# A change to a kernel

A Trainium2 kernel in raw Bass for eight cores. Each change is traced through the code before it is run; then its result is given, and at the end why.

## The inputs

From the reference program:

~~~python
kernel_name = 'mk_seq_preln_d1_jaxref_2048_45414f'
def setup_inputs(seed: int = 0):
    np.random.seed(seed)
    _w = jnp.asarray
    def _L0_attn_setup():
        import jax, jax.numpy as jnp
        import numpy as np
        ROPE_THETA = 10000.0
        def rope(t, rot_dim):
            S = t.shape[-2]
            half = rot_dim // 2
            inv_freq = 1.0 / ROPE_THETA ** (jnp.arange(0, rot_dim, 2, dtype=jnp.float32) / rot_dim)
            freqs = jnp.arange(S, dtype=jnp.float32)[:, None] * inv_freq[None, :]
            freqs = jnp.repeat(freqs, 2, axis=-1)
            cos, sin = (jnp.cos(freqs), jnp.sin(freqs))
            t_rot, t_pass = (t[..., :rot_dim], t[..., rot_dim:])
            x = t_rot.reshape(*t_rot.shape[:-1], half, 2)
            rh = jnp.stack([-x[..., 1], x[..., 0]], axis=-1).reshape(t_rot.shape)
            t_rot = t_rot * cos + rh * sin
            return jnp.concatenate([t_rot, t_pass], axis=-1)
        def feature_map(x):
            norm = jnp.sqrt(jnp.sum(x * x, axis=-1, keepdims=True))
            return x / jnp.maximum(norm, 1e-12)
        key = jax.random.key(seed)
        kx, kwi, kwo = jax.random.split(key, 3)
        B, S, D = (8, 4096, 2048)
        scale = 0.02
        return {'X': jax.random.normal(kx, (B, S, D), dtype=jnp.float32), 'W_in': jax.random.normal(kwi, (3 * D, D), dtype=jnp.float32) * scale, 'b_in': jnp.zeros((3 * D,), dtype=jnp.float32), 'W_out': jax.random.normal(kwo, (D, D), dtype=jnp.float32) * scale, 'b_out': jnp.zeros((D,), dtype=jnp.float32)}
    _L0_attn_in = _L0_attn_setup()
    def _L0_ffn_setup():
        import jax, jax.numpy as jnp
        import numpy as np
        B, S, D, E, TOPK = (4, 2048, 2048, 8, 2)
        key = jax.random.key(seed)
        k1, k2, k3 = jax.random.split(key, 3)
        x = jax.random.normal(k1, (B, S, D), dtype=jnp.float32)
        gate_w = jax.random.normal(k2, (E, D), dtype=jnp.float32) * 0.02
        expert_w = jax.random.normal(k3, (E, D, D), dtype=jnp.float32) / np.sqrt(D)
        expert_b = jnp.zeros((E, D), dtype=jnp.float32)
        return {'x': x, 'gate_w': gate_w, 'expert_w': expert_w, 'expert_b': expert_b}
    _L0_ffn_in = _L0_ffn_setup()
    _d = {
        "L0_attn_X": _L0_attn_in["X"],
        "L0_attn_W_in": _L0_attn_in["W_in"],
        "L0_attn_b_in": _L0_attn_in["b_in"],
        "L0_attn_W_out": _L0_attn_in["W_out"],
        "L0_attn_b_out": _L0_attn_in["b_out"],
        "L0_ffn_gate_w": _L0_ffn_in["gate_w"],
        "L0_ffn_expert_w": _L0_ffn_in["expert_w"],
        "L0_ffn_expert_b": _L0_ffn_in["expert_b"],
    }
    _x0 = _d["L0_attn_X"]
    _d["L0_attn_X"] = jax.random.normal(jax.random.fold_in(jax.random.key(seed), 1), (4, 2048, 2048), dtype=_x0.dtype)
    del _x0
    return _d
~~~

## The kernel

This version passes the check below. Parts that the changes do not touch are left out, as marked.

~~~python
import numpy as np
import ml_dtypes
import concourse.bass as bass
import concourse.mybir as mybir
from concourse.bass_utils import run_bass_kernel_spmd
F32 = mybir.dt.float32
BF16 = mybir.dt.bfloat16
U32 = mybir.dt.uint32
I32 = mybir.dt.int32
U8 = mybir.dt.uint8
AF = mybir.ActivationFunctionType
ALU = mybir.AluOpType
AXX = mybir.AxisListType.X
N_CORES = 8
LN_EPS = 1.0e-5
NORM_EPS = 1.0e-12
D = 2048
T = 2048
TO = 1024
ND = 16
NE = 8
NTA = T // 128
NTO = TO // 128
CH = 512
NR = 10
NB = 5
LAG = 6
NPB = 8
NS = 23
WC = [416, 416, 416, 416, 384]
CO = [0, 416, 832, 1248, 1664]
NC = len(WC)
RS = 16 * 416 * 2
EARLY = [2, 5, 8, 11, 14, 17]
LATE = [7, 15, 17, 18, 19, 20, 21, 22]
CAST_FROM = [4, 6, 3, 3, 3]
CAST = [(c, e) for c in range(NC) for e in range(CAST_FROM[c], NE)]
PIECES = [(c, e, h) for c, e in CAST for h in range(2)]
NSTG = 4
NG = 4
KORD = [0, 4, 1, 5, 2, 6, 3, 7, 8, 9, 10, 11, 12, 13, 14, 15]
G_K, G_V, G_Q, G_O, G_E = 0, 64, 128, 160, 192
def buf(e):
    return (e + 4) % 8
def k_group(o_pos, c):
    return c * 8 + o_pos if o_pos < 8 else 32 + (o_pos - 8) * 4 + c
class Program:
    def __init__(self):
        self.nc = bass.Bass("TRN2", target_bir_lowering=False, dynamic_dma_scratch_size=4096)
    def sb(self, name, shape, dtype, offset):
        return self.nc.alloc_sbuf_tensor_at(name, shape, dtype, offset=offset)
    def declare(self):
        nc = self.nc
        def inp(name, shape, dt=F32):
            return nc.dram_tensor(name, shape, dt, kind="ExternalInput").ap()
        self.x_all = inp("x_all", [T, D])
        self.cosT = inp("cosT", [4, 128, 4, CH], BF16)
        self.sinT = inp("sinT", [4, 128, 4, CH], BF16)
        self.w_k = inp("w_k", [ND, 128, D])
        self.w_v = inp("w_v", [ND, 128, D])
# ... lines 61 to 65 left out
        self.e_w = [inp(f"e_w{c}", [NE, 128, ND * WC[c]]) for c in range(NC)]
        self.e_b = inp("e_b", [NE, D])
        self.y = nc.dram_tensor("y", [TO, D], F32, kind="ExternalOutput").ap()
        K = 1024
        B = (nc.sbuf_base + 63) // 64 * 64
# ... lines 71 to 77 left out
        self.wr = [sb(f"wr{i}", [128, ND, 128], BF16, B + (128 + 4 * i) * K) for i in range(NR)]
# ... lines 79 to 92 left out
        def slot(j):
            return B + (4 * j if j < 18 else 180 + 4 * (j - 18)) * K
# ... lines 95 to 97 left out
        E = B + 200 * K
        self.oh = sb("oh", [128, 2 * NTO, 128], BF16, E)
        self.stg = [sb(f"stg{i}", [128, 416], F32, E + 1664 * i) for i in range(NSTG)]
        Z = E + 1664 * NSTG
        GAP = B + 72 * K
# ... lines 103 to 106 left out
        EB = Z + 3 * 3328
# ... lines 108 to 110 left out
        def pack(o, end, items):
            for name, shape, dt in items:
                n = int(np.prod(shape[1:])) * (2 if dt == BF16 else 4)
                self.small[name] = sb(name, shape, dt, o)
                o += (n + 31) // 32 * 32
            assert o <= end, o - end
# ... lines 117 to 149 left out
        self.x1a = nc.dram_tensor("x1a", [NC - 1, TO, 416], F32).ap()
        self.x1b = nc.dram_tensor("x1b", [TO, 384], F32).ap()
        self.x2d = nc.dram_tensor("x2d", [TO, D], BF16).ap()
        self.yd = [nc.dram_tensor(f"yd{c}", [2 * TO, WC[c]], F32).ap() for c in range(NC)]
        self.e_wb = [nc.dram_tensor(f"e_wb{c}", [n, 128, ND * WC[c]], BF16).ap() for c, n in enumerate(NE - a for a in CAST_FROM)]
        self.ps = [nc.alloc_psum_tensor(f"ps{i}", [128, 512], F32) for i in range(NB)]
        self.ptr = [nc.alloc_psum_tensor(f"ptr{i}", [128, 512], F32) for i in range(2)]
        self.psm = nc.alloc_psum_tensor("psm", [128, 512], F32)
        def sem(n):
            return nc.alloc_semaphore(n)
        self.d_x = [sem(f"d_x{i}") for i in range(3)]
        self.d_tab = [sem(f"d_tab{i}") for i in range(2)]
        self.d_w = [sem(f"d_w{i}") for i in range(NR)]
# ... lines 163 to 168 left out
        self.d_xg = [sem(f"d_xg{i}") for i in range(NS)]
# ... lines 170 to 180 left out
        self.d_out = sem("d_out")
        for n in ("iota", "ident", "stat", "std", "nm", "xln", "tr", "tre", "mm", "kev", "rope",
                  "sq", "add", "ss", "nrm", "vp", "avec", "qev", "qr", "xi", "xev",
                  "stat2", "std2", "nm2", "xln2", "xln2b", "tr2", "tre2", "tre2b", "lg", "lgc", "msk", "pp", "rw", "oh", "hot", "ix",
                  "idx", "tab", "wid", "tr3", "trea", "treb", "dst", "yev",
                  "dif", "wgt", "hotg", "gx", "gs", "eh", "opr", "cmb", "fout", "foutp"):
            self.small["s_" + n] = sem("s_" + n)
    def S(self, n):
        return self.small["s_" + n]
    def x_slot(self, t):
        return t if t < 5 else (t - 5) % 3
    def x_read(self, t):
        if t < 3:
            return self.d_x[t], 16
        if t < 5:
            return self.d_xi[t - 3], 16
        return self.d_x[(t - 5) % 3], 16 * ((t - 5) // 3 + 2)
    def wbuf(self, i, c):
        return self.ring[:, RS * i:RS * i + ND * WC[c] * 2].bitcast(BF16)
    def ps_tr(self, i):
        return self.ptr[i][:, :].bitcast(BF16)
    def landed(self, c, e):
        return 16 * (5 + (1 if e < 4 else 0) + c * (2 if e < len(EARLY) else 1))
    def stage(self, n):
        return self.stg0[n % 8] if n < NS else self.stg[(n - NS) % NSTG]
    def stored(self, n):
        return self.d_y0[n % 8] if n < NS else self.d_y[(n - NS) % NSTG]
    def bank(self, n):
        if n < NS:
            return self.ps[(G_E + n) % NB]
        return [*self.ptr, self.psm, *self.ps][(n - NS) % 8]
    def bank_free(self, te, G):
        p = G - NB
        if p < 0:
            return
        if p < G_V:
            te.wait_ge(self.S("kev"), p + 1)
        elif p < G_Q:
            te.wait_ge(self.S("vp"), p - G_V + 1)
        elif p < G_O:
            te.wait_ge(self.S("qev"), p - G_Q + 1)
        elif p < G_E:
            te.wait_ge(self.S("xev"), p - G_O + 1)
        else:
            te.wait_ge(self.S("yev"), p - G_E + 1)
    def pe(self, te):
        S = self.S
        sm = self.small
        def transpose_tile(t):
            te.wait_ge(S("xln"), t + 1)
            for b in range(2):
                n = 2 * t + b
                if n >= 2:
                    te.wait_ge(S("tre"), n - 1)
                for i in range(8):
                    dc = b * 8 + i
                    tr = te.transpose(self.ps_tr(b)[:, i * 128:(i + 1) * 128],
                                      self.xln[t % 2][:, dc * 128:(dc + 1) * 128],
                                      sm["ident"][:, :])
                tr.then_inc(S("tr"), 1)
        def proj(G, seq, c):
            ps = self.ps[G % NB]
            te.wait_ge(self.d_w[seq % NR], 16 * (seq // NR + 1))
            self.bank_free(te, G)
            xh = self.xlnT[c // 2]
            lo = (c % 2) * CH
            for dc in range(ND):
                mm = te.matmul(ps[:, :], self.wr[seq % NR][:, dc, :], xh[:, dc, lo:lo + CH],
                               start=(dc == 0), stop=(dc == ND - 1))
            mm.then_inc(S("mm"), 1)
        te.wait_ge(S("ident"), 1)
        for t in range(4):
            transpose_tile(t)
        for c in range(4):
            te.wait_ge(S("tre"), 8 * (c + 1))
            for j in range(8):
                proj(k_group(j, c), j, c)
                if j % 2 == 1 and c < 3:
                    transpose_tile(4 * (c + 1) + j // 2)
        for j in range(8, 16):
            for c in range(4):
                proj(k_group(j, c), j, c)
        for o in range(16):
            for c in range(4):
                proj(G_V + o * 4 + c, 16 + o, c)
                if o == 0 and c in (1, 3):
                    for cc in (c - 1, c):
                        if cc == 0:
# ... lines 269 to 277 left out
        def o_group(i):
            t, q = i // 4, i % 4
            G = G_O + i
            ps = self.ps[G % NB]
            if i == 0:
                te.wait_ge(S("qr"), 8)
                te.wait_ge(S("qev"), 32)
            if t == 0:
                te.wait_ge(self.d_wo[q], 16)
            self.bank_free(te, G)
            for dc in range(ND):
                mm = te.matmul(ps[:, :], self.yT[:, dc, t * 128:(t + 1) * 128],
                               self.wo[q][:, dc, :], start=(dc == 0), stop=(dc == ND - 1))
            mm.then_inc(S("mm"), 1)
        def transpose2(t):
            te.wait_ge(S("xln2"), t + 1)
            for b in range(2):
                if t == NTO - 1 and b == 1:
                    te.wait_ge(S("xln2b"), 1)
                n = 2 * t + b
                if n >= 2:
                    te.wait_ge(S("tre2"), n - 1)
                for i in range(8):
                    dc = b * 8 + i
                    tr = te.transpose(self.ps_tr(b)[:, i * 128:(i + 1) * 128],
                                      self.xln2[t % 2][:, dc * 128:(dc + 1) * 128],
                                      sm["ident"][:, :])
                tr.then_inc(S("tr2"), 1)
        def logits(t):
            if t == 0:
                te.wait_ge(self.d_cst, 16)
            else:
                te.wait_ge(S("lgc"), t)
                te.wait_ge(S("rw"), t)
            te.wait_ge(S("tre2"), 2 * t + (1 if t == NTO - 1 else 2))
            if t == NTO - 1:
                te.wait_ge(S("tre2b"), 1)
            for dc in range(ND):
                mm = te.matmul(self.psm[:, 0:NE], self.x2T[:, dc, :],
                               sm["gw"][:, dc, :], start=(dc == 0), stop=(dc == ND - 1))
            mm.then_inc(S("lg"), 1)
        def prefix(t):
            te.wait_ge(S("msk"), t + 1)
            if t > 0:
                te.wait_ge(S("rw"), t)
            mm = te.matmul(self.psm[:, 16:16 + NE], sm["upper"][:, :], sm["mb"][:, t, :],
                           start=True, stop=(t == 0))
            if t > 0:
                mm = te.matmul(self.psm[:, 16:16 + NE], sm["oneb"][:, :], sm["sb"][:, t, :],
                               start=False, stop=True)
            if t == NTO - 1:
                mm = te.matmul(self.psm[:, 32:32 + NE], sm["oneb"][:, :], sm["sb"][:, NTO, :],
                               start=True, stop=True)
            mm.then_inc(S("pp"), 1)
        for i in range(32):
            o_group(i)
            t = i // 4
            if t >= 2 and i % 4 == 1:
                prefix(t - 2)
            if t >= 1 and i % 4 == 2:
                transpose2(t - 1)
            if t >= 1 and i % 4 == 3:
                logits(t - 1)
        prefix(6)
        transpose2(7)
        logits(7)
        prefix(7)
        te.wait_ge(S("oh"), NTO)
        te.wait_ge(S("hot"), 1)
        for i in range(2 * NTO):
            mm = te.matmul(self.psm[:, 64:64 + 3 * NS], self.oh[:, i, :],
                           sm["hot"][:, i, :, :].rearrange("p a b -> p (a b)"),
                           start=(i == 0), stop=(i == 2 * NTO - 1))
        mm.then_inc(S("ix"), 1)
        RV = bass.RuntimeValue
        at = [te.alloc_register(f"at{j}") for j in range(NS)]
# ... lines 354 to 356 left out
        def transpose3(j):
            te.wait_ge(self.d_xg[j], 16)
            for b in range(2):
                if j > 0:
                    te.wait_ge(S("trea" if b == 0 else "treb"), j)
                for i in range(8):
                    dc = b * 8 + i
                    tr = te.transpose(self.ps_tr(b)[:, i * 128:(i + 1) * 128],
                                      self.xg[j][:, dc * 128:(dc + 1) * 128],
                                      sm["ident"][:, :])
                tr.then_inc(S("tr3"), 1)
        def expert(c, j):
            W = WC[c]
            n = c * NS + j
            ps = self.bank(n)
            if j < 7 or j == 8:
# ... lines 373 to 375 left out
                else:
                    te.wait_ge(self.d_w[buf(e)], self.landed(c, e))
            if c == 0:
                te.wait_ge(S("trea"), j + 1)
# ... lines 380 to 402 left out
            te.matmul(ps[:, 0:W], sm["eh"][0:NE, j:j + 1].to_broadcast([NE, 128]), self.eb[c % 2][:, 0:W],
                      start=False, stop=True).then_inc(S("mm"), 1)
        def gates():
            te.wait_ge(S("hotg"), 1)
            for i in range(2 * NTO):
                mm = te.matmul(self.psm[:, 160:160 + 3 * NS], self.oh[:, i, :],
                               sm["hotg"][:, i, :, :].rearrange("p a b -> p (a b)"),
                               start=(i == 0), stop=(i == 2 * NTO - 1))
            mm.then_inc(S("gx"), 1)
        transpose3(0)
        transpose3(1)
# ... lines 414 to 420 left out
    def act(self, s):
        S = self.S
        sm = self.small
        def apply(t):
            s.wait_ge(S("nm"), t + 1)
            if t >= 2:
                s.wait_ge(S("tr"), 2 * (t - 1))
            s.activation(out=self.xln[t % 2][:, :], in_=self.xs[self.x_slot(t)][:, :], func=AF.Identity,
                         scale=sm["rstd"][:, t:t + 1], bias=sm["negm"][:, t:t + 1]).then_inc(S("xln"), 1)
        def root(t):
            s.wait_ge(S("stat"), t + 1)
            s.activation(out=sm["std"][:, t:t + 1], in_=sm["stat"][:, t, 1:2], func=AF.Sqrt,
                         bias=sm["eps"][:, 0:1]).then_inc(S("std"), 1)
        def untranspose(t):
            h, tt = t // NTO, t % NTO
            for b in range(2):
                s.wait_ge(S("tr"), 2 * t + b + 1)
                s.activation(out=self.xlnT[h][:, 8 * b:8 * b + 8, tt * 128:(tt + 1) * 128],
                             in_=self.ps_tr(b)[:, :].rearrange("p (a b) -> p a b", a=8),
                             func=AF.Copy).then_inc(S("tre"), 1)
        def k_out(o_pos, c):
            G = k_group(o_pos, c)
            o = KORD[o_pos]
            s.wait_ge(S("mm"), G + 1)
            s.activation(out=self.kT[:, o, c * CH:(c + 1) * CH], in_=self.ps[G % NB][:, :],
                         func=AF.Identity, bias=sm["bcol"][:, o:o + 1]).then_inc(S("kev"), 1)
# ... lines 447 to 465 left out
        def square(n):
            if n == 0:
                s.wait_ge(S("rope"), 16)
            if n >= 8:
                s.drain()
            if n >= 2:
                s.wait_ge(S("add"), n - 1)
            s.activation(out=self.sq[n % 2][:, :], in_=self.kT[:, KORD[n], :],
                         func=AF.Square).then_inc(S("sq"), 1)
# ... lines 475 to 487 left out
        for qi in range(16):
            o = KORD[qi]
            for c in range(2):
                G = G_Q + qi * 2 + c
                s.wait_ge(S("mm"), G + 1)
                if qi == 0:
                    s.wait_ge(S("avec"), 1)
# ... lines 495 to 504 left out
        def residual(t):
            if t == 0:
                s.wait_ge(S("opr"), 1)
            s.wait_ge(self.d_xi[t % 4], 16 * (t // 4 + 1 + (t % 4 < 2)))
            s.activation(out=self.x1[t % 4][:, :], in_=self.x1[t % 4][:, :], func=AF.Identity,
                         scale=sm["opr"][:, t:t + 1], bias=sm["negm"][:, t:t + 1]).then_inc(S("xi"), 1)
        def untranspose2(t):
            for b in range(1 if t == NTO - 1 else 2):
                s.wait_ge(S("tr2"), 2 * t + b + 1)
                if b == 0 and t >= 1:
                    s.wait_ge(S("lg"), t)
                s.activation(out=self.x2T[:, 8 * b:8 * b + 8, :],
                             in_=self.ps_tr(b)[:, :].rearrange("p (a b) -> p a b", a=8),
                             func=AF.Copy).then_inc(S("tre2"), 1)
# ... lines 519 to 534 left out
        def untranspose3(j):
            s.wait_ge(S("tr3"), 2 * j + 1)
            s.activation(out=self.xg[j][:, 0:1024], in_=self.ps_tr(0)[:, :],
                         func=AF.Copy).then_inc(S("trea"), 1)
        def y_out(c, j):
            n = c * NS + j
            s.wait_ge(S("mm"), G_E + n + 1)
            if 8 <= n < NS:
                s.wait_ge(self.stored(n), 16 * (n // 8))
# ... lines 544 to 549 left out
            s.activation(out=self.stage(n)[:, 0:WC[c]], in_=self.bank(n)[:, 0:WC[c]],
                         func=AF.Identity, scale=sm["gs"][:, j:j + 1]).then_inc(S("yev"), 1)
        s.wait_ge(S("mm"), G_E)
        def load0(e):
            s.wait_ge(self.d_pc[e], 32)
            s.dma_start(out=self.wbuf(buf(e), 0), in_=self.e_wb[0][NE - 1 - e]).then_inc(self.d_first[e], 16)
        load0(4)
        load0(5)
# ... lines 558 to 576 left out
    def dve(self, v):
        S = self.S
        sm = self.small
# ... lines 580 to 600 left out
        def stats(t):
            xs = self.xs[self.x_slot(t)]
            v.wait_ge(*self.x_read(t))
            v.drain()
            for c in range(4):
                v.bn_stats(out=sm["bn6"][:, 6 * c:6 * c + 6], in_=xs[:, c * 512:(c + 1) * 512])
            v.drain()
            v.bn_aggr(out=sm["stat"][:, t, :], in_=sm["bn6"][:, :]).then_inc(S("stat"), 1)
        def scales(t):
            v.wait_ge(S("std"), t + 1)
            v.reciprocal(out=sm["rstd"][:, t:t + 1], in_=sm["std"][:, t:t + 1])
            v.drain()
            v.scalar_tensor_tensor(out=sm["negm"][:, t:t + 1], in0=sm["stat"][:, t, 0:1], scalar=-1.0,
                                   in1=sm["rstd"][:, t:t + 1], op0=ALU.mult,
                                   op1=ALU.mult).then_inc(S("nm"), 1)
        def rotate(ev, od, out_ev, out_od, tc, ts):
            v.drain()
            v.tensor_mul(out=self.rt[0][:, :], in0=ev, in1=tc)
            v.tensor_mul(out=self.rt[1][:, :], in0=od, in1=ts)
            v.tensor_mul(out=self.rt[2][:, :], in0=od, in1=tc)
            v.tensor_mul(out=self.rt[3][:, :], in0=ev, in1=ts)
            v.drain()
            v.tensor_sub(out=out_ev, in0=self.rt[0][:, :], in1=self.rt[1][:, :])
            return v.tensor_add(out=out_od, in0=self.rt[2][:, :], in1=self.rt[3][:, :])
        def rope_k(c, i):
            v.wait_ge(S("kev"), c * 8 + 2 * i + 2)
            v.wait_ge(self.d_tab[c % 2], 32 * (c // 2 + 1))
            ev = self.kT[:, i, c * CH:(c + 1) * CH]
            od = self.kT[:, 4 + i, c * CH:(c + 1) * CH]
            rotate(ev, od, ev, od, self.tcos[c % 2][:, i, :], self.tsin[c % 2][:, i, :]).then_inc(S("rope"), 1)
# ... lines 631 to 652 left out
        def v_out(n):
            o, c = n // 4, n % 4
            G = G_V + n
            v.wait_ge(S("mm"), G + 1)
            v.scalar_tensor_tensor(out=self.pb[n % NPB][:, :], in0=self.ps[G % NB][:, :],
                                   scalar=sm["bcol"][:, 16 + o:17 + o],
                                   in1=self.kT[:, o, c * CH:(c + 1) * CH],
                                   op0=ALU.add, op1=ALU.mult).then_inc(S("vp"), 1)
        def v_sum(n):
            o, c = n // 4, n % 4
            if n < 4:
                v.wait_ge(S("nrm"), c + 1)
                v.tensor_scalar(out=self.acc[:, c * CH:(c + 1) * CH], in0=self.acc[:, c * CH:(c + 1) * CH],
                                scalar1=NORM_EPS, scalar2=None, op0=ALU.max)
                v.drain()
                v.reciprocal(out=self.acc[:, c * CH:(c + 1) * CH], in_=self.acc[:, c * CH:(c + 1) * CH])
            v.drain()
            v.scalar_tensor_tensor(out=self.junk[:, :], in0=self.pb[n % NPB][:, :], scalar=1.0,
                                   in1=self.acc[:, c * CH:(c + 1) * CH], op0=ALU.mult, op1=ALU.mult,
                                   accum_out=sm["apart"][:, o, c:c + 1])
# ... lines 673 to 695 left out
        def add_bias(t):
            if t == 0:
                v.wait_ge(self.d_bo, 16)
            v.wait_ge(S("xi"), t + 1)
            v.tensor_add(out=self.x1[t % 4][:, :], in0=self.x1[t % 4][:, :], in1=self.bo[:, :])
        def o_out(i):
            t, q = i // 4, i % 4
            G = G_O + i
            v.wait_ge(S("mm"), G + 1)
            v.scalar_tensor_tensor(out=self.x1[t % 4][:, q * 512:(q + 1) * 512], in0=self.ps[G % NB][:, :],
                                   scalar=1.0, in1=self.x1[t % 4][:, q * 512:(q + 1) * 512],
                                   op0=ALU.mult, op1=ALU.add).then_inc(S("xev"), 1)
        def stats2(t, c):
            v.drain()
            v.bn_stats(out=sm["bn6"][:, 6 * c:6 * c + 6], in_=self.x1[t % 4][:, c * 512:(c + 1) * 512])
        def moments2(t):
            v.drain()
            v.bn_aggr(out=sm["st2"][:, t, :], in_=sm["bn6"][:, :]).then_inc(S("stat2"), 1)
        def scales2(t):
            v.wait_ge(S("std2"), t + 1)
            v.reciprocal(out=sm["rstd2"][:, t:t + 1], in_=sm["std2"][:, t:t + 1])
            v.drain()
            v.scalar_tensor_tensor(out=sm["negm2"][:, t:t + 1], in0=sm["st2"][:, t, 0:1], scalar=-1.0,
                                   in1=sm["rstd2"][:, t:t + 1], op0=ALU.mult,
                                   op1=ALU.mult).then_inc(S("nm2"), 1)
        def choose(t):
            v.wait_ge(S("lg"), t + 1)
            v.tensor_copy(out=sm["logit"][:, t, :], in_=self.psm[:, 0:NE]).then_inc(S("lgc"), 1)
            v.drain()
            v.max(out=sm["top"][:, t, :], in_=sm["logit"][:, t, :])
            v.drain()
            v.max_index(out=sm["topi"][:, t, :], in_max=sm["top"][:, t, :], in_values=sm["logit"][:, t, :])
            v.drain()
            v.tensor_copy(out=sm["topf"][:, t, :], in_=sm["topi"][:, t, 0:2])
            v.drain()
            v.tensor_scalar(out=sm["m"][:, 2 * t, :], in0=sm["iota_e"][:, :], scalar1=sm["topf"][:, t, 0:1],
                            scalar2=None, op0=ALU.is_equal)
            v.tensor_scalar(out=sm["m"][:, 2 * t + 1, :], in0=sm["iota_e"][:, :], scalar1=sm["topf"][:, t, 1:2],
                            scalar2=None, op0=ALU.is_equal)
            v.drain()
            v.tensor_add(out=sm["mb"][:, t, :], in0=sm["m"][:, 2 * t, :], in1=sm["m"][:, 2 * t + 1, :])
            v.drain()
            v.tensor_add(out=sm["sb"][:, t + 1, :], in0=sm["sb"][:, t, :],
                         in1=sm["mb"][:, t, :]).then_inc(S("msk"), 1)
        def place(t):
            v.wait_ge(S("pp"), t + 1)
            v.scalar_tensor_tensor(out=sm["junk8"][:, 0, :], in0=self.psm[:, 16:16 + NE], scalar=1.0,
                                   in1=sm["m"][:, 2 * t, :], op0=ALU.mult, op1=ALU.mult,
                                   accum_out=sm["rank"][:, 2 * t:2 * t + 1])
            v.scalar_tensor_tensor(out=sm["junk8"][:, 1, :], in0=self.psm[:, 16:16 + NE], scalar=1.0,
                                   in1=sm["m"][:, 2 * t + 1, :], op0=ALU.mult, op1=ALU.mult,
                                   accum_out=sm["rank"][:, 2 * t + 1:2 * t + 2]).then_inc(S("rw"), 1)
            v.drain()
            v.tensor_tensor(out=sm["ge"][:, :, :],
                            in0=sm["rank"][:, 2 * t:2 * t + 2].unsqueeze(2).to_broadcast([128, 2, 7]),
                            in1=sm["thr"][:, 1:NE].unsqueeze(1).to_broadcast([128, 2, 7]), op=ALU.is_ge)
            v.drain()
            v.tensor_reduce(out=sm["hi"][:, 2 * t:2 * t + 2], in_=sm["ge"][:, :, :], axis=AXX, op=ALU.add)
            v.drain()
            v.scalar_tensor_tensor(out=sm["lo"][:, 2 * t:2 * t + 2], in0=sm["hi"][:, 2 * t:2 * t + 2], scalar=-128.0,
                                   in1=sm["rank"][:, 2 * t:2 * t + 2], op0=ALU.mult, op1=ALU.add)
            v.drain()
            for k in range(2):
                o = v.tensor_scalar(out=self.oh[:, 2 * t + k, :], in0=sm["iota_f"][:, :],
                                    scalar1=sm["lo"][:, 2 * t + k:2 * t + k + 1], scalar2=None,
                                    op0=ALU.is_equal)
            o.then_inc(S("oh"), 1)
        add_bias(0)
        for t in range(NTO):
            v.drain()
            for q in range(4):
                o_out(4 * t + q)
                if q > 0:
                    stats2(t, q - 1)
                if q == 2 and t >= 2:
                    place(t - 2)
            stats2(t, 3)
            moments2(t)
            if t + 1 < NTO:
                add_bias(t + 1)
            scales2(t)
            if t == NTO - 1:
                v.drain()
                v.wait_ge(self.d_sx[t % 2], 16 * (t // 2))
                v.tensor_scalar(out=self.xln2[t % 2][:, 1024:D], in0=self.x1[t % 4][:, 1024:D],
                                scalar1=sm["rstd2"][:, t:t + 1], scalar2=sm["negm2"][:, t:t + 1],
                                op0=ALU.mult, op1=ALU.add).then_inc(S("xln2b"), 1)
            if t >= 1:
                choose(t - 1)
        place(6)
        v.wait_ge(S("tr2"), 2 * NTO)
        v.wait_ge(S("lg"), NTO - 1)
        v.tensor_copy(out=self.x2T[:, 8:16, :], in_=self.ps_tr(1)[:, :].rearrange("p (a b) -> p a b", a=8)
                      ).then_inc(S("tre2b"), 1)
        choose(7)
        EX = [128, NS, NE]
        HT = [128, 2 * NTO, NS]
        t = NTO - 1
# ... lines 794 to 811 left out
        v.tensor_tensor(out=sm["te"][:, :, :], in0=sm["low"][:, :, :],
                        in1=sm["til"][:, :].unsqueeze(1).to_broadcast([128, 2 * NE, NE]), op=ALU.mult)
        v.scalar_tensor_tensor(out=sm["lo"][:, 2 * t:2 * t + 2], in0=sm["hi"][:, 2 * t:2 * t + 2], scalar=-128.0,
                               in1=sm["rank"][:, 2 * t:2 * t + 2], op0=ALU.mult, op1=ALU.add)
# ... lines 816 to 839 left out
        v.drain()
        v.tensor_reduce(out=sm["ej"][:, :], in_=sm["cmp"][:, :, :], axis=AXX, op=ALU.add)
        v.wait_ge(S("ix"), 1)
        v.tensor_copy(out=sm["map"][:, :, :].rearrange("p a b -> p (a b)"), in_=self.psm[:, 64:64 + 3 * NS])
        v.drain()
        v.scalar_tensor_tensor(out=sm["dst0"][:, :], in0=sm["map"][:, 2, :], scalar=128.0, in1=sm["map"][:, 1, :],
                               op0=ALU.mult, op1=ALU.add)
        v.drain()
        v.tensor_scalar(out=sm["wrap"][:, :], in0=sm["dst0"][:, :], scalar1=1024.0, scalar2=-1024.0,
                        op0=ALU.is_ge, op1=ALU.mult)
        v.drain()
        v.tensor_add(out=sm["idx"][:, :], in0=sm["dst0"][:, :], in1=sm["wrap"][:, :]).then_inc(S("idx"), 1)
        v.tensor_scalar(out=sm["cj"][:, :], in0=sm["ej"][:, :], scalar1=float(NE - 1), scalar2=None, op0=ALU.min)
        v.tensor_scalar(out=sm["inv"][:, :], in0=sm["map"][:, 0, :], scalar1=-16384.0, scalar2=16384.0,
                        op0=ALU.mult, op1=ALU.add)
        v.drain()
        v.tensor_scalar(out=sm["st"][:, :], in0=sm["cj"][:, :], scalar1=4.0, scalar2=-8.0 * RS,
                        op0=ALU.is_ge, op1=ALU.mult)
        v.tensor_scalar(out=sm["cj"][:, :], in0=sm["cj"][:, :], scalar1=float(RS), scalar2=float(self.RB + 4 * RS),
                        op0=ALU.mult, op1=ALU.add)
        v.drain()
        v.tensor_add(out=sm["tab"][:, 0:NS], in0=sm["cj"][:, :], in1=sm["st"][:, :]).then_inc(S("tab"), 1)
        v.tensor_add(out=sm["dst"][:, :], in0=sm["dst0"][:, :], in1=sm["inv"][:, :]).then_inc(S("dst"), 1)
        v.tensor_tensor(out=sm["skip"][:, 0, :], in0=sm["se"][:, NE:2 * NE], in1=sm["early"][:, :], op=ALU.is_gt)
        v.tensor_tensor(out=sm["skip"][:, 1, :], in0=sm["se"][:, NE:2 * NE], in1=sm["early"][:, :], op=ALU.is_le)
        v.drain()
        for k in range(2):
            o = v.scalar_tensor_tensor(out=sm["wid"][:, k, :], in0=sm["skip"][:, k, :], scalar=4096.0,
                                       in1=sm["wrow"][:, :], op0=ALU.mult, op1=ALU.add)
        o.then_inc(S("wid"), 1)
        v.tensor_sub(out=sm["dif"][:, :, 0:1], in0=sm["top"][:, :, 0:1], in1=sm["top"][:, :, 1:2])
        v.tensor_sub(out=sm["dif"][:, :, 1:2], in0=sm["top"][:, :, 1:2],
# ... lines 872 to 890 left out
        def untranspose3(j):
            v.wait_ge(S("tr3"), 2 * j + 2)
            v.tensor_copy(out=self.xg[j][:, 1024:2048], in_=self.ps_tr(1)[:, :]).then_inc(S("treb"), 1)
# ... lines 894 to 903 left out
        def combine(m):
            W = WC[m // NG]
            xc = self.xc[m % 2][:, :, :].rearrange("p a b -> p (a b)")[:, 0:2 * W]
            y0 = self.y0[:, :, :].rearrange("p a b -> p (a b)")[:, 0:2 * W]
            y1 = self.y1[:, :, :].rearrange("p a b -> p (a b)")[:, 0:2 * W]
            v.wait_ge(self.d_xc[m % 2], 16 * (m // 2 + 1))
            v.wait_ge(self.d_yl, 32 * (m + 1))
            v.tensor_add(out=xc, in0=xc, in1=y0)
            v.drain()
            v.tensor_add(out=xc, in0=xc, in1=y1).then_inc(S("cmb"), 1)
# ... lines 914 to 922 left out
    def pool(self, g):
        S = self.S
        sm = self.small
# ... lines 926 to 931 left out
        g.iota(sm["thr"][:, :], [[128, NE]], channel_multiplier=0, allow_small_or_imprecise_dtypes=True)
        g.iota(sm["iota_p"][:, :], [[1, 1]], channel_multiplier=1,
               allow_small_or_imprecise_dtypes=True).then_inc(S("iota"), 1)
        def done_with(seq):
            if seq < 16:
                return k_group(seq, 3) + 1
            if seq < 32:
                return G_V + (seq - 16) * 4 + 4
            return G_Q + (seq - 32) * 2 + 2
        left = list(PIECES)
        def piece():
            c, e, h = left.pop(0)
            n = ND * WC[c] // 2
            g.dma_start(out=self.e_wb[c][NE - 1 - e, :, h * n:(h + 1) * n],
                        in_=self.e_w[c][NE - 1 - e, :, h * n:(h + 1) * n]).then_inc(self.d_pc[e], 16)
        for seq in range(48):
            if seq < 3:
                g.wait_ge(*self.x_read(seq + 1))
            if seq >= NR:
                g.wait_ge(S("mm"), done_with(seq - NR))
            if seq < 16:
                src = self.w_k[KORD[seq]]
            elif seq < 32:
                src = self.w_v[seq - 16]
            else:
                src = self.w_q[KORD[seq - 32]]
            g.dma_start(out=self.wr[seq % NR][:, :, :].rearrange("p a b -> p (a b)"),
                        in_=src).then_inc(self.d_w[seq % NR], 16)
            if seq == NR - 1:
                g.dma_start(out=sm["gw"][:, :, :].rearrange("p a b -> p (a b)"),
                            in_=self.g_w).then_inc(self.d_cst, 16)
                for t in (11, 15):
                    g.wait_ge(*self.x_read(t))
                    for _ in range(4):
                        piece()
            if 18 <= seq < 42:
                piece()
            if seq in (18, 22, 26, 28, 30, 32):
                piece()
            if seq in (29, 33, 37, 41):
                n = (seq - 29) // 4
                g.wait_ge(S("vp"), 16 * (n + 1))
                g.dma_start(out=self.wo[n][:, :, :].rearrange("p a b -> p (a b)"),
                            in_=self.w_o[n]).then_inc(self.d_wo[n], 16)
        lim_y = g.to_reg(2 * TO - 1)
        lim_w = g.to_reg(NE * 128 - 1)
        def load0(e):
            g.dma_start(out=self.wbuf(buf(e), 0), in_=self.e_w[0][NE - 1 - e]).then_inc(self.d_w[buf(e)], 16)
        def load(c, e, late):
            if (c, e) in CAST:
                src = self.e_wb[c]
                g.wait_ge(self.d_pc[e], 32 * sum((i, e) in CAST for i in range(c + 1)))
            else:
                src = self.e_w[c]
            if late and e < len(EARLY):
                g.wait_ge(self.d_w[buf(e)], self.landed(c, e) - 16)
            g.indirect_dma_start(out=self.wbuf(buf(e), c), out_offset=None, in_=src.rearrange("e p f -> (e p) f"),
                                 in_offset=bass.IndirectOffsetOnAxis(ap=sm["wid"][:, late, e:e + 1], axis=0),
                                 bounds_check=lim_w, oob_is_err=False).then_inc(self.d_w[buf(e)], 16)
        g.wait_ge(S("mm"), G_O)
        g.wait_ge(S("qr"), 8)
        for i in range(4):
            g.wait_ge(self.d_xi[i], 16 * (1 + (i < 2)))
        for e in range(4):
            load0(e)
        while left:
            piece()
        for i in range(4):
            g.wait_ge(self.d_x1[i], 64)
        for i in range(2):
            g.wait_ge(self.d_sx[i], 64)
        def load_bias(c):
            g.dma_start(out=self.eb[c % 2][:, 0:WC[c]],
                        in_=self.e_b[:, CO[c]:CO[c] + WC[c]]).then_inc(self.d_eb[c % 2], 16)
        g.wait_ge(S("hot"), 1)
        load_bias(0)
        load_bias(1)
        g.wait_ge(S("idx"), 1)
        def gather(j):
            g.indirect_dma_start(out=self.xg[j][:, :], out_offset=None, in_=self.x2d,
                                 in_offset=bass.IndirectOffsetOnAxis(ap=sm["idx"][:, j:j + 1], axis=0)
                                 ).then_inc(self.d_xg[j], 16)
        for j in range(8):
            gather(j)
        g.wait_ge(S("dst"), 1)
        g.wait_ge(S("wid"), 1)
        for c in range(NC):
            for j in range(NS):
                n = c * NS + j
                g.wait_ge(S("yev"), n + 1)
                g.indirect_dma_start(out=self.yd[c], out_offset=bass.IndirectOffsetOnAxis(ap=sm["dst"][:, j:j + 1], axis=0),
                                     in_=self.stage(n)[:, 0:WC[c]], in_offset=None,
                                     bounds_check=lim_y, oob_is_err=False).then_inc(self.stored(n), 16)
                if c == 0 and j + 8 < NS:
                    gather(j + 8)
                if c < NC - 1:
                    if j in EARLY:
                        load(c + 1, EARLY.index(j), 0)
                    if j in LATE:
                        load(c + 1, LATE.index(j), 1)
                if j == 0 and 1 <= c < NC - 1:
                    load_bias(c + 1)
        fin = self.fin[2]
# ... lines 1035 to 1040 left out
    def sp(self, s):
        S = self.S
        sm = self.small
        def table(c):
            k = c % 2
            s.dma_start(out=self.tcos[k][:, :, :], in_=self.cosT[c]).then_inc(self.d_tab[k], 16)
            s.dma_start(out=self.tsin[k][:, :, :], in_=self.sinT[c]).then_inc(self.d_tab[k], 16)
        for t in range(NTA):
# ... lines 1049 to 1054 left out
            s.dma_start(out=self.xs[self.x_slot(t)][:, :],
                        in_=self.x_all[t * 128:(t + 1) * 128, :]).then_inc(self.x_read(t)[0], 16)
            if t == 1:
                s.dma_start(out=sm["bcol"][:, :], in_=self.b_col).then_inc(self.d_bc, 16)
# ... lines 1059 to 1069 left out
        for k in range(2):
            s.dma_start(out=self.tcos[k][:, :, :], in_=self.cosT[k]).then_inc(self.d_tab[k], 16)
            s.dma_start(out=self.tsin[k][:, :, :], in_=self.sinT[k]).then_inc(self.d_tab[k], 16)
        s.wait_ge(S("mm"), G_O)
        s.wait_ge(S("qr"), 8)
        def x_in(t):
            s.dma_start(out=self.x1[t % 4][:, :],
                        in_=self.x_all[t * 128:(t + 1) * 128, :]).then_inc(self.d_xi[t % 4], 16)
# ... lines 1078 to 1095 left out
        def pairs(a, g):
            return a[g * 256:(g + 1) * 256, :].rearrange("(p i) w -> p (i w)", i=2)
        def flat(b, c):
            return b[:, :, :].rearrange("p i w -> p (i w)")[:, 0:2 * WC[c]]
        def out_rows(c, g):
            return self.y[g * 256:(g + 1) * 256, CO[c]:CO[c] + WC[c]].rearrange("(p i) w -> p i w", i=2)
        def all_rows(c):
            if c == 0:
                for k in range(8):
                    s.wait_ge(self.d_y0[k], 16 * ((NS - k + 7) // 8))
            else:
                for k in range(NSTG):
                    s.wait_ge(self.d_y[k], 16 * ((c * NS - k + NSTG - 1) // NSTG))
        def xc_in(m):
            c, g = m // NG, m % NG
            s.dma_start(out=flat(self.xc[m % 2], c), in_=pairs(self.x1a[c], g)).then_inc(self.d_xc[m % 2], 16)
        def y_in(m):
            c, g = m // NG, m % NG
            if g == 0:
                all_rows(c)
            for k, y in enumerate((self.y0, self.y1)):
                s.dma_start(out=flat(y, c),
                            in_=pairs(self.yd[c][k * TO:(k + 1) * TO, :], g)).then_inc(self.d_yl, 16)
        def xc_out(m):
            c, g = m // NG, m % NG
            s.dma_start(out=out_rows(c, g), in_=self.xc[m % 2][:, :, :]).then_inc(self.d_cs[m % 2], 16)
        M = (NC - 1) * NG
# ... lines 1123 to 1138 left out
        c = NC - 1
        s.wait_ge(S("mm"), G_E + c * NS + 9)
        for g in range(NG):
            s.dma_start(out=flat(self.fin[g][0], c), in_=pairs(self.x1b, g)).then_inc(self.d_fx, 16)
        all_rows(c)
        for g in range(NG):
            s.dma_start(out=flat(self.fin[g][1], c),
                        in_=pairs(self.yd[c][0:TO, :], g)).then_inc(self.d_fy[g], 16)
        for g in range(NG):
            if g == 2:
# ... lines 1149 to 1155 left out
    def build(self):
        self.declare()
        with self.nc.Block() as blk:
            blk.tensor(self.pe)
            blk.scalar(self.act)
            blk.vector(self.dve)
            blk.gpsimd(self.pool)
            blk.sync(self.sp)
        return self.nc
# ... lines 1165 to 1167 left out
    def by_tile(w):
        return np.ascontiguousarray(
            w[perm].reshape(ND, 128, ND, 128).transpose(0, 3, 2, 1).reshape(ND, 128, D))
    def by_chunk(w):
        return np.ascontiguousarray(
            w.reshape(ND, 128, 4, 512).transpose(2, 1, 0, 3).reshape(4, 128, ND * 512))
    def by_width(w, c):
        return np.ascontiguousarray(
            w.reshape(ND, 128, D)[:, :, CO[c]:CO[c] + WC[c]].transpose(1, 0, 2).reshape(128, ND * WC[c]))
    b3 = b_in.reshape(3, D)[:, perm].reshape(3, ND, 128)
    b_col = np.ascontiguousarray(np.concatenate([b3[1], b3[2], b3[0]], axis=0).T)
    inv = 1.0 / (10000.0 ** (np.arange(0, rot, 2, dtype=np.float64) / rot))
    ang = inv[:, None] * np.arange(T, dtype=np.float64)[None, :]
    def table(f):
        a = f(ang).astype(ml_dtypes.bfloat16)
        return a.reshape(4, 128, 4, CH).transpose(2, 1, 0, 3)
# ... lines 1184 to 1190 left out
def kernel(L0_attn_X, L0_attn_W_in, L0_attn_b_in, L0_attn_W_out, L0_attn_b_out,
           L0_ffn_gate_w, L0_ffn_expert_w, L0_ffn_expert_b):
    X = np.asarray(L0_attn_X, dtype=np.float32)
# ... lines 1194 to 1213 left out
~~~

## The check

Each version is built for the chip and then run in the instruction-level simulator with its race detector on. The run must end, and the outputs must be finite and agree with the reference within bounds. A version can fail by a data race, a semaphore race, a deadlock, NaN or inf, wrong values, a read of memory that it has not written, or a refusal by the build. The simulator fills memory that was never written with NaN and refuses most reads of bytes that still belong to an earlier tile.

## Change 1, to the kernel above

~~~diff
--- before.py
+++ after.py
@@ -33,13 +33,21 @@
 RS = 16 * 416 * 2
 EARLY = [2, 5, 8, 11, 14, 17]
 LATE = [7, 15, 17, 18, 19, 20, 21, 22]
-CAST_FROM = [4, 6, 3, 3, 3]
+CAST_FROM = [4, 4, 4, 4, 3]
 CAST = [(c, e) for c in range(NC) for e in range(CAST_FROM[c], NE)]
 PIECES = [(c, e, h) for c, e in CAST for h in range(2)]
 NSTG = 4
 NG = 4
 KORD = [0, 4, 1, 5, 2, 6, 3, 7, 8, 9, 10, 11, 12, 13, 14, 15]
 G_K, G_V, G_Q, G_O, G_E = 0, 64, 128, 160, 192
+def w_buf(seq):
+    return seq % NR if seq < 40 else 7 + (seq - 40) % 3
+def w_count(seq):
+    return sum(w_buf(i) == w_buf(seq) for i in range(seq + 1))
+def w_total(i):
+    return sum(w_buf(seq) == i for seq in range(48))
+def w_last(i, seq):
+    return max(k for k in range(seq) if w_buf(k) == i)
 def buf(e):
     return (e + 4) % 8
 def k_group(o_pos, c):
@@ -200,7 +208,7 @@
     def ps_tr(self, i):
         return self.ptr[i][:, :].bitcast(BF16)
     def landed(self, c, e):
-        return 16 * (5 + (1 if e < 4 else 0) + c * (2 if e < len(EARLY) else 1))
+        return 16 * (w_total(buf(e)) + (1 if e < 4 else 0) + c * (2 if e < len(EARLY) else 1))
     def stage(self, n):
         return self.stg0[n % 8] if n < NS else self.stg[(n - NS) % NSTG]
     def stored(self, n):
@@ -240,12 +248,12 @@
                 tr.then_inc(S("tr"), 1)
         def proj(G, seq, c):
             ps = self.ps[G % NB]
-            te.wait_ge(self.d_w[seq % NR], 16 * (seq // NR + 1))
+            te.wait_ge(self.d_w[w_buf(seq)], 16 * w_count(seq))
             self.bank_free(te, G)
             xh = self.xlnT[c // 2]
             lo = (c % 2) * CH
             for dc in range(ND):
-                mm = te.matmul(ps[:, :], self.wr[seq % NR][:, dc, :], xh[:, dc, lo:lo + CH],
+                mm = te.matmul(ps[:, :], self.wr[w_buf(seq)][:, dc, :], xh[:, dc, lo:lo + CH],
                                start=(dc == 0), stop=(dc == ND - 1))
             mm.then_inc(S("mm"), 1)
         te.wait_ge(S("ident"), 1)
@@ -332,13 +340,12 @@
         for i in range(32):
             o_group(i)
             t = i // 4
-            if t >= 2 and i % 4 == 1:
-                prefix(t - 2)
+            if t >= 1 and i % 4 == 1:
+                transpose2(t - 1)
             if t >= 1 and i % 4 == 2:
-                transpose2(t - 1)
+                logits(t - 1)
             if t >= 1 and i % 4 == 3:
-                logits(t - 1)
-        prefix(6)
+                prefix(t - 1)
         transpose2(7)
         logits(7)
         prefix(7)
@@ -765,11 +772,11 @@
             v.drain()
             for q in range(4):
                 o_out(4 * t + q)
-                if q > 0:
-                    stats2(t, q - 1)
-                if q == 2 and t >= 2:
+                stats2(t, q)
+                if q == 0 and t >= 2:
                     place(t - 2)
-            stats2(t, 3)
+                if q == 2 and t >= 1:
+                    choose(t - 1)
             moments2(t)
             if t + 1 < NTO:
                 add_bias(t + 1)
@@ -780,8 +787,6 @@
                 v.tensor_scalar(out=self.xln2[t % 2][:, 1024:D], in0=self.x1[t % 4][:, 1024:D],
                                 scalar1=sm["rstd2"][:, t:t + 1], scalar2=sm["negm2"][:, t:t + 1],
                                 op0=ALU.mult, op1=ALU.add).then_inc(S("xln2b"), 1)
-            if t >= 1:
-                choose(t - 1)
         place(6)
         v.wait_ge(S("tr2"), 2 * NTO)
         v.wait_ge(S("lg"), NTO - 1)
@@ -848,7 +853,8 @@
         v.tensor_scalar(out=sm["wrap"][:, :], in0=sm["dst0"][:, :], scalar1=1024.0, scalar2=-1024.0,
                         op0=ALU.is_ge, op1=ALU.mult)
         v.drain()
-        v.tensor_add(out=sm["idx"][:, :], in0=sm["dst0"][:, :], in1=sm["wrap"][:, :]).then_inc(S("idx"), 1)
+        v.tensor_add(out=sm["idx"][:, 0:8], in0=sm["dst0"][:, 0:8], in1=sm["wrap"][:, 0:8]).then_inc(S("idx"), 1)
+        v.tensor_add(out=sm["idx"][:, 18:20], in0=sm["dst0"][:, 18:20], in1=sm["wrap"][:, 18:20])
         v.tensor_scalar(out=sm["cj"][:, :], in0=sm["ej"][:, :], scalar1=float(NE - 1), scalar2=None, op0=ALU.min)
         v.tensor_scalar(out=sm["inv"][:, :], in0=sm["map"][:, 0, :], scalar1=-16384.0, scalar2=16384.0,
                         op0=ALU.mult, op1=ALU.add)
@@ -859,6 +865,10 @@
                         op0=ALU.mult, op1=ALU.add)
         v.drain()
         v.tensor_add(out=sm["tab"][:, 0:NS], in0=sm["cj"][:, :], in1=sm["st"][:, :]).then_inc(S("tab"), 1)
+        v.tensor_add(out=sm["wrap"][:, :], in0=sm["wrap"][:, :], in1=sm["inv"][:, :])
+        v.drain()
+        for a, b in ((8, 18), (20, NS)):
+            v.tensor_add(out=sm["idx"][:, a:b], in0=sm["dst0"][:, a:b], in1=sm["wrap"][:, a:b])
         v.tensor_add(out=sm["dst"][:, :], in0=sm["dst0"][:, :], in1=sm["inv"][:, :]).then_inc(S("dst"), 1)
         v.tensor_tensor(out=sm["skip"][:, 0, :], in0=sm["se"][:, NE:2 * NE], in1=sm["early"][:, :], op=ALU.is_gt)
         v.tensor_tensor(out=sm["skip"][:, 1, :], in0=sm["se"][:, NE:2 * NE], in1=sm["early"][:, :], op=ALU.is_le)
@@ -938,6 +948,8 @@
             if seq < 32:
                 return G_V + (seq - 16) * 4 + 4
             return G_Q + (seq - 32) * 2 + 2
+        def load0(e):
+            g.dma_start(out=self.wbuf(buf(e), 0), in_=self.e_w[0][NE - 1 - e]).then_inc(self.d_w[buf(e)], 16)
         left = list(PIECES)
         def piece():
             c, e, h = left.pop(0)
@@ -947,26 +959,30 @@
         for seq in range(48):
             if seq < 3:
                 g.wait_ge(*self.x_read(seq + 1))
+            if seq == 40:
+                g.wait_ge(S("mm"), done_with(33))
+                load0(0)
+                g.wait_ge(S("mm"), done_with(36))
+                load0(1)
             if seq >= NR:
-                g.wait_ge(S("mm"), done_with(seq - NR))
+                g.wait_ge(S("mm"), done_with(w_last(w_buf(seq), seq)))
             if seq < 16:
                 src = self.w_k[KORD[seq]]
             elif seq < 32:
                 src = self.w_v[seq - 16]
             else:
                 src = self.w_q[KORD[seq - 32]]
-            g.dma_start(out=self.wr[seq % NR][:, :, :].rearrange("p a b -> p (a b)"),
-                        in_=src).then_inc(self.d_w[seq % NR], 16)
+            g.dma_start(out=self.wr[w_buf(seq)][:, :, :].rearrange("p a b -> p (a b)"),
+                        in_=src).then_inc(self.d_w[w_buf(seq)], 16)
             if seq == NR - 1:
                 g.dma_start(out=sm["gw"][:, :, :].rearrange("p a b -> p (a b)"),
                             in_=self.g_w).then_inc(self.d_cst, 16)
-                for t in (11, 15):
-                    g.wait_ge(*self.x_read(t))
-                    for _ in range(4):
-                        piece()
-            if 18 <= seq < 42:
+                g.wait_ge(*self.x_read(15))
+                for _ in range(8):
+                    piece()
+            if 18 <= seq < 44:
                 piece()
-            if seq in (18, 22, 26, 28, 30, 32):
+            if seq in (18, 20, 22, 24, 26, 28, 30, 32):
                 piece()
             if seq in (29, 33, 37, 41):
                 n = (seq - 29) // 4
@@ -975,8 +991,7 @@
                             in_=self.w_o[n]).then_inc(self.d_wo[n], 16)
         lim_y = g.to_reg(2 * TO - 1)
         lim_w = g.to_reg(NE * 128 - 1)
-        def load0(e):
-            g.dma_start(out=self.wbuf(buf(e), 0), in_=self.e_w[0][NE - 1 - e]).then_inc(self.d_w[buf(e)], 16)
+        lim_t = g.to_reg(TO - 1)
         def load(c, e, late):
             if (c, e) in CAST:
                 src = self.e_wb[c]
@@ -992,10 +1007,9 @@
         g.wait_ge(S("qr"), 8)
         for i in range(4):
             g.wait_ge(self.d_xi[i], 16 * (1 + (i < 2)))
-        for e in range(4):
+        for e in range(2, 4):
             load0(e)
-        while left:
-            piece()
+        assert not left
         for i in range(4):
             g.wait_ge(self.d_x1[i], 64)
         for i in range(2):
@@ -1009,8 +1023,8 @@
         g.wait_ge(S("idx"), 1)
         def gather(j):
             g.indirect_dma_start(out=self.xg[j][:, :], out_offset=None, in_=self.x2d,
-                                 in_offset=bass.IndirectOffsetOnAxis(ap=sm["idx"][:, j:j + 1], axis=0)
-                                 ).then_inc(self.d_xg[j], 16)
+                                 in_offset=bass.IndirectOffsetOnAxis(ap=sm["idx"][:, j:j + 1], axis=0),
+                                 bounds_check=lim_t, oob_is_err=False).then_inc(self.d_xg[j], 16)
         for j in range(8):
             gather(j)
         g.wait_ge(S("dst"), 1)
~~~

### Trace

1. The diff, hunk by hunk.
   - `CAST_FROM` becomes `[4, 4, 4, 4, 3]`, which alters the `e_wb` shapes, `CAST` and `PIECES`.
   - `w_buf`, `w_count`, `w_total` and `w_last` remap `wr` and `d_w` for seq 40 to 47 onto buffers 7 to 9.
   - `landed` uses `w_total`, and `proj` uses `w_buf` and `w_count`.
   - PE: `transpose2`, `logits` and `prefix` of t-1 move to i%4 = 1, 2, 3.
   - DVE: `stats2(t, q)` follows each `o_out`, `place(t-2)` moves to q=0, and `choose(t-1)` moves to q=2.
   - `idx` is written in four ranges. Columns 8:18 and 20:23 add `inv`, and `wrap` is updated in place.
   - Pool: `load0(0)` and `load0(1)` move to seq 40, the pieces are redistributed, and `assert not left` is added.
   - `gather` gains `lim_t`, and out-of-range rows are skipped.

2. Piece count. `CAST` has 4·4+5 = 21 pairs, so 42 pieces. Issued: 8 at seq 9, 26 over seq 18 to 43, and 8 extras (18, 20, 22, 24, 26, 28, 30, 32). That makes 42, so the list is never popped empty and the assert holds.

3. `e_wb` indices. For c<4 the first dimension is 4 and e runs 4 to 7, so `NE - 1 - e` is 3 to 0. For c=4 it is 5 and e=3 gives 4. Can `lim_w` = 1023 let an indirect load leave a 512-row source? By the layout used in `load0`, expert e's rows should be (7-e)·128+p, at most 511 for e=4. A skipped load adds 4096, beyond the limit. `wrow` itself is left out. For `d_pc`, e=4 counts 32, 64, 96, 128, 160 over c, and e=3 has only c=4 at 32. These match two pieces per pair in issue order.

4. Ring remap. Seq 40 takes buffer 7 (last user 37), 41 takes 8 (38), 42 takes 9 (39), 43 takes 7 (40), and 47 takes 8 (44). Seq 40 waits `done_with(37)` = 128+10+2 = 140. `w_count(40)` = 5 (7, 17, 27, 37, 40), so `proj` waits for 80. `w_total` is 4 for buffers 0 to 6 and 7, 7, 6 for 7, 8, 9 (buffer 9: 9, 19, 29, 39, 42, 45). The old constant 5 in `landed` becomes 4 for buffers 4 to 6, so `landed(0,0)` = 16·(4+1) = 80: four weight loads plus one `load0`. Buffer 7 gives 16·8 = 128. Counts agree.
   Can Pool block PE? At seq 40 the loads to 39 are issued, so PE reaches group count 138 without seq 40. No cycle.

5. Memory under the early `load0`. `wr` spans B+128K to B+168K in 4K steps, and `RS` is 13K. The start of `ring` is left out. If eight buffers end at 180K, where slots 18 and up begin, the base is 76K. Then buffer 4 is 128 to 141K (`wr` 0 to 3) and buffer 5 is 141 to 154K (`wr` 3 to 6). `load0(0)` waits `done_with(33)` = 132, past the last reader of `wr` 3. `load0(1)` waits `done_with(36)` = 138, past `wr` 6. Later seqs use only 156K and up. The waits fit that layout, and the exact base cannot be confirmed.

6. Semaphore `d_w[4]`. Seq 34 raises it from 48 to 64, and `proj` of seq 34 waits for 64. `load0(0)` also adds 16, after `mm` 132, but seq 34's groups give counts 133 and 134. So can `load0(0)` be in flight before the seq 34 wait passes? Yes: no Pool wait between seq 34 and 40 covers that landing (`done_with(29)` is 120, and the `vp` wait concerns DVE). The Trainium skill's DMA page says two DMAs in flight on one semaphore can fill each other's count, and that neither queue nor engine orders their completion. This is a true exposure.
   `d_w[5]` is different, since `mm` 138 implies seq 35 was already consumed.

7. How would the check treat step 6? The version before uses the same form: all pieces go out on the Pool queue without landing waits, `d_pc[4]` collects c=0 and then c=2, and ACT waits `d_pc[e]` for 32. That version passes. This does not establish safety on the chip; it only suggests the detector accepts successive increments from one issuing queue. The question stays open, with reduced weight.

8. PE and DVE order. For t=1, PE issues groups 4, 5, `transpose2(0)`, group 6, `logits(0)`, group 7, `prefix(0)`. DVE runs `o_out` 4, 5, 6, `choose(0)`, then `o_out` 7. `choose(0)` waits `lg` 1, after group 6. `prefix(0)` waits `msk` 1, raised by `choose(0)`. For t=4, `logits(3)` needs `lgc` 3 (`choose(2)`, tile 3) and `rw` 3 (`place(2)`, q=0 of tile 4), while `place(2)` needs `pp` 3, from group 15's slot. For t=7, `prefix(6)` needs `msk` 7 from q=2 and `rw` 6 from `place(5)`. `place(6)` after the loop gets `pp` 7. No cycle between these two engines.

9. ACT's part. `choose(t-1)` now precedes `moments2(t)`. If ACT took the std root of tile t before `untranspose2(t-1)`, it would wait on DVE in a ring. That order lies in lines left out. The natural sequence untransposes t-1 first, because tile t's moments need its fourth group.

10. Bank `psm`. `place(t-2)` reads columns 16:24 and raises `rw`; `logits(t-1)` waits `rw` t-1. `choose(t-1)` reads 0:8 before raising `msk`, which `prefix(t-1)` awaits. So PE never writes the bank during a DVE read. Each group completes before the next `start`, so a cleared bit harms no open group.

11. DVE data. `stats2` begins with `v.drain()`, so it reads finished `x1` columns. `choose` does not touch `bn6`, and `moments2` drains.

12. Index ranges: 0:8, 8:18, 18:20, 20:23 cover 23 columns. Columns 0:8 and 18:20 read `wrap` before it is altered. `inv` is written two drains before the `wrap` addition, and a drain precedes 8:18. Pool waits `idx` for gathers 0 to 7 and `dst` for the rest; the `dst` increment is on a later DVE instruction, and that queue is FIFO.

13. Skipped gather rows. An invalid row has 16384 added and exceeds 1023, so old bytes stay in that row of `xg`. Could they be NaN, or spread through the transposes? Slots 18 and 19 are exempted, which suggests a choice by contents, but the former tenants of the other slots are left out. In the matmul such a row would be an output row only, and the scatter with `lim_y` drops it. No printed line shows a bad byte.

14. Weighing. No certain fault was found. The riskiest access is `load0(0)` on `d_w[4]` while seq 34 is outstanding. Its memory side is closed by `g.wait_ge(S("mm"), done_with(33))`; its count side rests on how the detector treats one Pool queue. Next come ACT's unseen order and stale `xg` rows. The forecast is a pass, with a semaphore race the likeliest failure.

Verdict before the run: it passes the check (chance of passing: 62 in 100).

### Result

The version failed with a semaphore race.

~~~text
SemaphoreRace: Pool (I-11127) increments semaphore 109:d_w4 from 64 to 80 and is not ordered after PE (I-2916)'s wait for it >= 64, which can be met by Pool (I-11107) (incremented it to 64) and also by this update: on hardware the wait may pass after either.
~~~

## Trying a fix

Step 6 found this: `d_w4` goes 48 to 64 with seq 34's load (I-11107) and 64 to 80 with `load0(0)` (I-11127), while PE's seq 34 wait for 64 (I-2916) precedes `mm` 133 or 134. Pool's `done_with(33)` gives only 132; `done_with(34)` covers both waits.

~~~diff
--- before.py
+++ after.py
@@ -961,5 +961,5 @@
                 g.wait_ge(*self.x_read(seq + 1))
             if seq == 40:
-                g.wait_ge(S("mm"), done_with(33))
+                g.wait_ge(S("mm"), done_with(34))
                 load0(0)
                 g.wait_ge(S("mm"), done_with(36))
~~~

Count 134 is raised after both seq 34 groups have passed their waits on `d_w4`, so the increment to 80 is ordered after them. `load0(1)` already waits for 138, past seq 35. PE can reach 134 without seq 40, whose own wait is 140, so no new cycle appears. The remaining risk is a fault the race hid: stale `xg` rows, ACT's order around `choose`, or the ring's unseen neighbours. Chance of passing: 77 in 100.

The patched version passed the check.

The run confirms that a gate of 134 closes the reported race and that no second fault stops the check; the patched version was not run on a chip. The patch cures the fault. It gives up the start of `load0(0)` alongside seq 34's two groups. Keeping `done_with(33)` and adding a Pool wait for `d_w[4]` at 64 would also order the increment; that was not run.

## Why change 1 failed

The deciding rule is the one step 6 cites from the Trainium skill's DMA page: two DMAs in flight on one semaphore can fill each other's count. On a chip PE could then multiply by stale `wr[4]` weights; this was not run.

The kernel before the change was protected by `g.wait_ge(S("mm"), G_O)`, 160, ahead of each of Pool's `load0` calls.

The trace in hindsight. Step 6 had the fault exactly. Step 7 went wrong: "it only suggests the detector accepts successive increments from one issuing queue". That assumed the `d_pc` waits met the same conditions as this one, without tracing when they run. One queue orders no completions across engines. Step 14 then said "No certain fault was found" and forecast a pass, although step 6 had called the exposure true.

The shared `d_pc[e]` counts that step 7 named remain in the patched version. Why the detector accepts them is not shown, and its pass settles nothing for the chip.

Step 4's count of 138 covers the wait before `load0(1)` but not seq 40's own wait for 140. With the loads to seq 39 issued, `mm` can get to 144, which covers both, so its conclusion of no cycle holds. The base in step 5 is inferred.

To carry over. When a DMA is moved earlier onto a semaphore that other loads share, check that its gate lies past the last wait for the previous count, or past the landing of the loads which that wait counts, not only past the last reader of the bytes it overwrites.
